# Reordering of the attention prologue across the four compute engines, with four QKV banks, a split input load and the bf16 identity built on another engine

A Trainium2 kernel in raw Bass, reviewed for correctness before it was run.

## The reference

~~~python
import numpy as np
import jax
import jax.numpy as jnp
def _softmax(x, axis=-1):
    return jax.nn.softmax(x, axis=axis)
def _gelu(x):
    return jax.nn.gelu(x, approximate=True)
def _silu(x):
    return jax.nn.silu(x)
def _sigmoid(x):
    return jax.nn.sigmoid(x)
def _layernorm(x, axis=-1, eps=1e-05):
    m = jnp.mean(x, axis=axis, keepdims=True)
    v = jnp.var(x, axis=axis, keepdims=True)
    return (x - m) / jnp.sqrt(v + eps)
def _scatter_add(tgt, idx, src, axis=0):
    return tgt.at[idx].add(src)
def _segment_sum(src, seg, n):
    return jax.ops.segment_sum(src, seg, n)
kernel_name = 'mk_hybrid_d1_jaxref_r8_80ab53'
def setup_inputs(seed: int=0):
    np.random.seed(seed)
    _w = jnp.asarray
    def _L0_attn_a_setup():
        import jax, jax.numpy as jnp
        import numpy as np
        D_MODEL = 128
        N_HEADS = 16
        HEAD_DIM = D_MODEL // N_HEADS
        ROPE_THETA = 10000.0
        EPS = 1e-06
        PAD_VAL = 1.0
        def _rope(x, cos, sin):
            x1 = x[..., 0::2]
            x2 = x[..., 1::2]
            r1 = x1 * cos - x2 * sin
            r2 = x1 * sin + x2 * cos
            return jnp.stack([r1, r2], axis=-1).reshape(x.shape)
        key = jax.random.key(seed)
        ks = jax.random.split(key, 5)
        w_scale = 1.0 / np.sqrt(D_MODEL)
        return {'x': jax.random.normal(ks[0], (4, 512, D_MODEL), jnp.float32), 'Wq': jax.random.normal(ks[1], (D_MODEL, D_MODEL), jnp.float32) * w_scale, 'Wk': jax.random.normal(ks[2], (D_MODEL, D_MODEL), jnp.float32) * w_scale, 'Wv': jax.random.normal(ks[3], (D_MODEL, D_MODEL), jnp.float32) * w_scale, 'Wo': jax.random.normal(ks[4], (D_MODEL, D_MODEL), jnp.float32) * w_scale}
    _L0_attn_a_in = _L0_attn_a_setup()
    def _L0_attn_b_setup():
        import jax, jax.numpy as jnp
        import numpy as np
        from jax import lax
        B, S, E, SD = (8, 512, 128, 8)
        def _reference_tuple_inner(x, W_in, b_in, W_g, b_g, W_out, b_out):
            embed_dim = W_in.shape[0]
            combined = jnp.einsum('bse,ec->bsc', x, W_in) + b_in
            embed = combined[..., :embed_dim]
            state_in = combined[..., embed_dim:]
            gate = jax.nn.sigmoid(jnp.einsum('bsc,cd->bsd', combined, W_g) + b_g)
            def step(state, gs):
                g, si = gs
                new = g * state + (1.0 - g) * si
                return (new, new)
            state0 = jnp.zeros((x.shape[0], state_in.shape[-1]), dtype=x.dtype)
            g_t = jnp.moveaxis(gate, 1, 0)
            si_t = jnp.moveaxis(state_in, 1, 0)
            final_state, states = lax.scan(step, state0, (g_t, si_t))
            states = jnp.moveaxis(states, 0, 1)
            out = jnp.einsum('bsc,cd->bsd', jnp.concatenate([embed, states], axis=-1), W_out) + b_out
            return (out, final_state)
        key = jax.random.key(seed)
        ks = jax.random.split(key, 4)
        x = jax.random.normal(ks[0], (B, S, E), dtype=jnp.float32)
        W_in = jax.random.normal(ks[1], (E, E + SD), dtype=jnp.float32) / np.sqrt(E)
        b_in = jnp.zeros((E + SD,), dtype=jnp.float32)
        W_g = jax.random.normal(ks[2], (E + SD, SD), dtype=jnp.float32) / np.sqrt(E + SD)
        b_g = jnp.zeros((SD,), dtype=jnp.float32)
        W_out = jax.random.normal(ks[3], (E + SD, E), dtype=jnp.float32) / np.sqrt(E + SD)
        b_out = jnp.zeros((E,), dtype=jnp.float32)
        return {'x': x, 'W_in': W_in, 'b_in': b_in, 'W_g': W_g, 'b_g': b_g, 'W_out': W_out, 'b_out': b_out}
    _L0_attn_b_in = _L0_attn_b_setup()
    def _L0_ffn_setup():
        import jax, jax.numpy as jnp
        import numpy as np
        E = 16
        K = 4
        G = 4
        TG = 2
        NS = 2
        H = 128
        I = 176
        SCALE = 1.0
        def _gate(x2d, gate_w, gate_bias):
            T = x2d.shape[0]
            logits = x2d.astype(jnp.float32) @ gate_w.astype(jnp.float32).T
            scores = jax.nn.sigmoid(logits)
            sfc = scores + gate_bias[None, :]
            grp = sfc.reshape(T, G, E // G)
            top2, _ = jax.lax.top_k(grp, 2)
            group_scores = top2.sum(-1)
            _, gidx = jax.lax.top_k(group_scores, TG)
            gmask = jnp.zeros((T, G), sfc.dtype).at[jnp.arange(T)[:, None], gidx].set(1.0)
            smask = jnp.repeat(gmask, E // G, axis=1) > 0
            tmp = jnp.where(smask, sfc, 0.0)
            _, topk_idx = jax.lax.top_k(tmp, K)
            topk_w = jnp.take_along_axis(scores, topk_idx, axis=1)
            topk_w = topk_w / (topk_w.sum(-1, keepdims=True) + 1e-20)
            return (topk_idx, topk_w * SCALE)
        key = jax.random.key(seed)
        ks = jax.random.split(key, 8)
        bound = 1.0 / np.sqrt(H)
        return {'hidden_states': jax.random.normal(ks[0], (1, 128, H), jnp.float32), 'gate_w': jax.random.uniform(ks[1], (E, H), jnp.float32, -bound, bound), 'gate_bias': jnp.zeros((E,), jnp.float32), 'gate_proj': jax.random.normal(ks[2], (E, I, H), jnp.float32) * 0.02, 'up_proj': jax.random.normal(ks[3], (E, I, H), jnp.float32) * 0.02, 'down_proj': jax.random.normal(ks[4], (E, H, I), jnp.float32) * 0.02, 'shared_gate_w': jax.random.normal(ks[5], (I * NS, H), jnp.float32) * 0.02, 'shared_up_w': jax.random.normal(ks[6], (I * NS, H), jnp.float32) * 0.02, 'shared_down_w': jax.random.normal(ks[7], (H, I * NS), jnp.float32) * 0.02}
    _L0_ffn_in = _L0_ffn_setup()
    _d = {'L0_attn_a_x': _L0_attn_a_in['x'], 'L0_attn_a_Wq': _L0_attn_a_in['Wq'], 'L0_attn_a_Wk': _L0_attn_a_in['Wk'], 'L0_attn_a_Wv': _L0_attn_a_in['Wv'], 'L0_attn_a_Wo': _L0_attn_a_in['Wo'], 'L0_attn_b_W_in': _L0_attn_b_in['W_in'], 'L0_attn_b_b_in': _L0_attn_b_in['b_in'], 'L0_attn_b_W_g': _L0_attn_b_in['W_g'], 'L0_attn_b_b_g': _L0_attn_b_in['b_g'], 'L0_attn_b_W_out': _L0_attn_b_in['W_out'], 'L0_attn_b_b_out': _L0_attn_b_in['b_out'], 'L0_ffn_gate_w': _L0_ffn_in['gate_w'], 'L0_ffn_gate_bias': _L0_ffn_in['gate_bias'], 'L0_ffn_gate_proj': _L0_ffn_in['gate_proj'], 'L0_ffn_up_proj': _L0_ffn_in['up_proj'], 'L0_ffn_down_proj': _L0_ffn_in['down_proj'], 'L0_ffn_shared_gate_w': _L0_ffn_in['shared_gate_w'], 'L0_ffn_shared_up_w': _L0_ffn_in['shared_up_w'], 'L0_ffn_shared_down_w': _L0_ffn_in['shared_down_w']}
    _x0 = _d['L0_attn_a_x']
    _d['L0_attn_a_x'] = jax.random.normal(jax.random.fold_in(jax.random.key(seed), 1), (2, 1024, 128), dtype=_x0.dtype)
    del _x0
    return _d
def reference(L0_attn_a_x, L0_attn_a_Wq, L0_attn_a_Wk, L0_attn_a_Wv, L0_attn_a_Wo, L0_attn_b_W_in, L0_attn_b_b_in, L0_attn_b_W_g, L0_attn_b_b_g, L0_attn_b_W_out, L0_attn_b_b_out, L0_ffn_gate_w, L0_ffn_gate_bias, L0_ffn_gate_proj, L0_ffn_up_proj, L0_ffn_down_proj, L0_ffn_shared_gate_w, L0_ffn_shared_up_w, L0_ffn_shared_down_w):
    def _L0_attn_a_ref(x, Wq, Wk, Wv, Wo):
        import jax, jax.numpy as jnp
        import numpy as np
        D_MODEL = 128
        N_HEADS = 16
        HEAD_DIM = D_MODEL // N_HEADS
        ROPE_THETA = 10000.0
        EPS = 1e-06
        PAD_VAL = 1.0
        def _rope(x, cos, sin):
            x1 = x[..., 0::2]
            x2 = x[..., 1::2]
            r1 = x1 * cos - x2 * sin
            r2 = x1 * sin + x2 * cos
            return jnp.stack([r1, r2], axis=-1).reshape(x.shape)
        B, S, D = x.shape
        def split_heads(t):
            return t.reshape(B, S, N_HEADS, HEAD_DIM).transpose(0, 2, 1, 3)
        q = split_heads(x @ Wq)
        k = split_heads(x @ Wk)
        v = split_heads(x @ Wv)
        freqs = 1.0 / ROPE_THETA ** (jnp.arange(0, HEAD_DIM, 2, dtype=jnp.float32) / HEAD_DIM)
        ang = jnp.arange(S, dtype=jnp.float32)[:, None] * freqs[None, :]
        cos = jnp.cos(ang)[None, None]
        sin = jnp.sin(ang)[None, None]
        q = _rope(q, cos, sin)
        k = _rope(k, cos, sin)
        q = jax.nn.relu(q)
        k = jax.nn.relu(k)
        v_pad = jnp.pad(v, ((0, 0), (0, 0), (0, 0), (0, 1)), constant_values=PAD_VAL)
        vk = jnp.einsum('bhke,bhkd->bhed', v_pad, k)
        num = jnp.einsum('bhed,bhld->bhle', vk, q)
        attn = num[..., :-1] / (num[..., -1:] + EPS)
        out = attn.transpose(0, 2, 1, 3).reshape(B, S, D)
        return out @ Wo
    def _L0_attn_b_ref(x, W_in, b_in, W_g, b_g, W_out, b_out):
        import jax, jax.numpy as jnp
        import numpy as np
        from jax import lax
        B, S, E, SD = (8, 512, 128, 8)
        def _reference_tuple_inner(x, W_in, b_in, W_g, b_g, W_out, b_out):
            embed_dim = W_in.shape[0]
            combined = jnp.einsum('bse,ec->bsc', x, W_in) + b_in
            embed = combined[..., :embed_dim]
            state_in = combined[..., embed_dim:]
            gate = jax.nn.sigmoid(jnp.einsum('bsc,cd->bsd', combined, W_g) + b_g)
            def step(state, gs):
                g, si = gs
                new = g * state + (1.0 - g) * si
                return (new, new)
            state0 = jnp.zeros((x.shape[0], state_in.shape[-1]), dtype=x.dtype)
            g_t = jnp.moveaxis(gate, 1, 0)
            si_t = jnp.moveaxis(state_in, 1, 0)
            final_state, states = lax.scan(step, state0, (g_t, si_t))
            states = jnp.moveaxis(states, 0, 1)
            out = jnp.einsum('bsc,cd->bsd', jnp.concatenate([embed, states], axis=-1), W_out) + b_out
            return (out, final_state)
        return _reference_tuple_inner(x, W_in, b_in, W_g, b_g, W_out, b_out)[0]
    def _L0_ffn_ref(hidden_states, gate_w, gate_bias, gate_proj, up_proj, down_proj, shared_gate_w, shared_up_w, shared_down_w):
        import jax, jax.numpy as jnp
        import numpy as np
        E = 16
        K = 4
        G = 4
        TG = 2
        NS = 2
        H = 128
        I = 176
        SCALE = 1.0
        def _gate(x2d, gate_w, gate_bias):
            T = x2d.shape[0]
            logits = x2d.astype(jnp.float32) @ gate_w.astype(jnp.float32).T
            scores = jax.nn.sigmoid(logits)
            sfc = scores + gate_bias[None, :]
            grp = sfc.reshape(T, G, E // G)
            top2, _ = jax.lax.top_k(grp, 2)
            group_scores = top2.sum(-1)
            _, gidx = jax.lax.top_k(group_scores, TG)
            gmask = jnp.zeros((T, G), sfc.dtype).at[jnp.arange(T)[:, None], gidx].set(1.0)
            smask = jnp.repeat(gmask, E // G, axis=1) > 0
            tmp = jnp.where(smask, sfc, 0.0)
            _, topk_idx = jax.lax.top_k(tmp, K)
            topk_w = jnp.take_along_axis(scores, topk_idx, axis=1)
            topk_w = topk_w / (topk_w.sum(-1, keepdims=True) + 1e-20)
            return (topk_idx, topk_w * SCALE)
        orig_shape = hidden_states.shape
        x = hidden_states.reshape(-1, H)
        topk_idx, topk_w = _gate(x, gate_w, gate_bias)
        combine_w = (jax.nn.one_hot(topk_idx, E, dtype=x.dtype) * topk_w[..., None]).sum(1)
        g = jnp.einsum('th,eih->tei', x, gate_proj)
        u = jnp.einsum('th,eih->tei', x, up_proj)
        act = jax.nn.silu(g) * u
        y = jnp.einsum('tei,ehi,te->th', act, down_proj, combine_w)
        sg = x @ shared_gate_w.T
        su = x @ shared_up_w.T
        y = y + jax.nn.silu(sg) * su @ shared_down_w.T
        return y.reshape(orig_shape)
    x = L0_attn_a_x
    x = x + _L0_attn_a_ref(_layernorm(x, axis=-1), L0_attn_a_Wq, L0_attn_a_Wk, L0_attn_a_Wv, L0_attn_a_Wo)
    x = x + _L0_ffn_ref(_layernorm(x, axis=-1), L0_ffn_gate_w, L0_ffn_gate_bias, L0_ffn_gate_proj, L0_ffn_up_proj, L0_ffn_down_proj, L0_ffn_shared_gate_w, L0_ffn_shared_up_w, L0_ffn_shared_down_w)
    x = x + _L0_attn_b_ref(_layernorm(x, axis=-1), L0_attn_b_W_in, L0_attn_b_b_in, L0_attn_b_W_g, L0_attn_b_b_g, L0_attn_b_W_out, L0_attn_b_b_out)
    x = x + _L0_ffn_ref(_layernorm(x, axis=-1), L0_ffn_gate_w, L0_ffn_gate_bias, L0_ffn_gate_proj, L0_ffn_up_proj, L0_ffn_down_proj, L0_ffn_shared_gate_w, L0_ffn_shared_up_w, L0_ffn_shared_down_w)
    return x
_drawn_inputs = setup_inputs
def setup_inputs(seed=0):
    import zlib
    import numpy as np
    out = dict(_drawn_inputs(seed))
    spreads = {'L0_attn_b_b_in': (0.0, 0.1),
     'L0_attn_b_b_g': (0.0, 0.8),
     'L0_attn_b_b_out': (0.0, 0.1),
     'L0_ffn_gate_bias': (0.0, 0.8)}
    factors = {'L0_ffn_gate_w': 8.0,
     'L0_ffn_gate_proj': 8.0,
     'L0_ffn_up_proj': 8.0,
     'L0_ffn_down_proj': 8.0,
     'L0_ffn_shared_gate_w': 4.155,
     'L0_ffn_shared_up_w': 4.111,
     'L0_ffn_shared_down_w': 4.161}
    for name, (base, spread) in spreads.items():
        noise = np.random.default_rng([zlib.crc32(name.encode()), seed]).standard_normal(out[name].shape)
        drawn = base * np.exp(spread * noise) if base else spread * noise
        out[name] = jnp.asarray(drawn.astype(out[name].dtype))
    for name, factor in factors.items():
        out[name] = (out[name] * factor).astype(out[name].dtype)
    return out
~~~

## The kernel before

This version passed the check below.

Parts that the change does not touch are left out, as marked.

~~~python
import concourse.bass as bass
from concourse import mybir
from contextlib import ExitStack
P = 128
BATCH, SEQ, D = 2, 1024, 128
TILES = BATCH * SEQ // P
BT = 4
BLK = BT * P
NBLK = TILES // BT
HEADS, HD = 16, 8
E, I, NS = 16, 176, 2
GROUPS, TOPG, TOPK = 4, 2, 4
GE = E // GROUPS
HALVES = 2
EH = E // HALVES
BAND = P // EH
HU = I // BAND
EU = HALVES * HU
SHARED = I * NS
UNITS = EU + -(-SHARED // P)
HID = UNITS * P
SHARED_AT = (0, HU + 1, 2 * HU + 2)
HALF_AT = (1, HU + 2)
SD = 8
KVW = D + HEADS
LN_EPS, DEN_EPS, TOPK_EPS = 1e-5, 1e-6, 1e-20
PARTS = 3
WCH = 5
PIECES = UNITS // WCH
RING = 3
LAG = 3
HBUF = 5
R_STATS, R_POW, R_Z, R_TURN, R_OUT, R_LO, R_LOGIT, R_SCORE, R_TURN_CW, R_CW_OUT = 0, 1, 3, 4, 5, 6, 6, 7, 22, 23
R_RANK = (8, 9, 10, 12, 13, 15, 16, 18, 19)
B_NUM, B_DEN, B_TURN, B_OUT, B_PROJ, B_SUM = 8, 9, 12, 13, 14, 15
M_TURN, M_SUM, M_STATS, M_POW, M_Z, M_TURN_Z, M_OUT = 0, 1, 2, 3, 5, 6, 7
M_EMB, M_EMB_OUT, M_GATE, M_SIG, M_SCAN, M_MIX, M_X = 8, 9, 11, 12, 14, 17, 18
Y_OUT = LAG - 1
O_TURN, O_SUM, O_TURN2, O_SUM2 = 0, 1, 6, 7
def hybrid_kernel(nc, A, out):
    f32, f32r, bf16 = mybir.dt.float32, mybir.dt.float32r, mybir.dt.bfloat16
    ALU, ACT, AX = mybir.AluOpType, mybir.ActivationFunctionType, mybir.AxisListType
    ds = bass.ds
    ctx = ExitStack()
    with ctx:
        def sb(name, shape, dt=f32):
            return ctx.enter_context(nc.sbuf_tensor(name, shape, dt))
        def sem(name):
            return ctx.enter_context(nc.semaphore(name))
# ... lines 50 to 121 left out
        cw_parts = sb("cw_parts", [P, BT, P], bf16)
        ident = sb("ident", [P, P])
        ident_bf = sb("ident_bf", [P, P], bf16)
        neg_half = sb("neg_half", [P, SEQ // P])
        class Norm:
            def __init__(self, name, n):
# ... lines 128 to 132 left out
                self.rstd = sb(f"{name}_rstd", [P, n])
                self.stats_ready, self.mv_ready = sem(f"{name}_stats_ready"), sem(f"{name}_mv_ready")
                self.vpe_ready, self.rstd_ready = sem(f"{name}_vpe_ready"), sem(f"{name}_rstd_ready")
                self.z_ready = sem(f"{name}_z_ready")
        attn_ln, route_ln, rec_ln = Norm("attn", SEQ // P), Norm("route", BT), Norm("rec", BT)
        ps = ctx.enter_context(nc.psum_tensor("ps", [P, 8, BLK], f32))
        PS_G, PS_U, PS_C, PS_Y, PS_A, PS_B = (0, 1), (2, 3), 4, 5, 6, 7
        def bank(b):
            return ps[:, b, :]
        def tiles(b):
            return ps[:, b, :].rearrange("p (t d) -> p t d", t=BT)
        psB_bf = ps[:, PS_B, 0:BLK // 2].bitcast(bf16)
        x_loaded, attn_loaded, const_loaded = sem("x_loaded"), sem("attn_loaded"), sem("const_loaded")
        piece_loaded = [sem(f"piece_loaded{i}") for i in range(RING)]
        piece_hi, piece_lo = sem("piece_hi"), sem("piece_lo")
        ident_zero, ident_ready = sem("ident_zero"), sem("ident_ready")
        z_turned, zT_ready, qkv_ready, rot_mul = sem("z_turned"), sem("zT_ready"), sem("qkv_ready"), sem("rot_mul")
        rot_ready, v_ready, qk_ready, kv_turned = sem("rot_ready"), sem("v_ready"), sem("qk_ready"), sem("kv_turned")
        qT_ready, kv_out, kv_summed, kv_ready = sem("qT_ready"), sem("kv_out"), sem("kv_summed"), sem("kv_ready")
        num_ready, den_ready, rden_ready, att_ready = sem("num_ready"), sem("den_ready"), sem("rden_ready"), sem("att_ready")
        att_turned, attT_ready, proj_ready, x_ready = sem("att_turned"), sem("attT_ready"), sem("proj_ready"), sem("x_ready")
        zr_turned, zrT_ready, xh_ready, xl_ready = sem("zr_turned"), sem("zrT_ready"), sem("xh_ready"), sem("xl_ready")
        logits_ready, scores_ready, route_step = sem("logits_ready"), sem("scores_ready"), sem("route_step")
        cw_split, cw_turned, routed = sem("cw_split"), sem("cw_turned"), sem("routed")
        g_ready, u_ready, c_ready = sem("g_ready"), sem("u_ready"), sem("c_ready")
        silu_ready, act_ready, hid_ready = sem("silu_ready"), sem("act_ready"), sem("hid_ready")
        hi_ready, lo_ready, down_done, y_out = sem("hi_ready"), sem("lo_ready"), sem("down_done"), sem("y_out")
        y_turned, xcur_ready, zm_turned, zmT_ready = sem("y_turned"), sem("xcur_ready"), sem("zm_turned"), sem("zmT_ready")
        emb_ps, embT_ready, siT_ready = sem("emb_ps"), sem("embT_ready"), sem("siT_ready")
        gate_ps, gT_ready, scan_step, mix_ready = sem("gate_ps"), sem("gT_ready"), sem("scan_step"), sem("mix_ready")
        out_ready, out_stored = sem("out_ready"), sem("out_stored")
        block = ctx.enter_context(nc.Block())
        ATTN_IN = ("w_qkv", "w_o", "head_mask", "cos", "sin")
        CONST_IN = ("w_route", "bias_route", "tile_inner", "thr_g", "lower_g", "expert_of", "b_in", "b_in_s",
                    "w_in", "w_g", "w_g_s", "b_g", "w_out", "w_out_s", "keep")
        place = {"w_qkv": w_qkv, "w_o": w_o, "head_mask": head_mask, "cos": cos_t, "sin": sin_t, "w_route": w_route,
                 "bias_route": bias_route, "tile_inner": tile_inner, "thr_g": thr_g, "lower_g": lower_g,
                 "expert_of": expert_of, "b_in": b_in, "b_in_s": b_in_s, "w_in": w_in, "w_g": w_g, "w_g_s": w_g_s,
                 "b_g": b_g, "w_out": w_out, "w_out_s": w_out_s, "keep": keep}
        ROUTE_STEPS, CW_SPLITS, MV_STEPS, SCAN_STEPS = 32, 2 * PARTS - 1, 6, 4
        FFN_BLOCKS = 2 * NBLK
        LAST_REC = NBLK + 1
        a_z, a_zT, a_bank = (z, zr, z, z), (zT, zrT, zT, zT), (0, 1, 0, 1)
        qkv_bank, q_bank, kv_bank = (2, 3), 4, 5
        def started(steps):
            return [steps, next(steps)]
        def beside(sides, u):
            for side in sides:
                while side[1] <= u:
                    side[1] = next(side[0], 2 * UNITS)
        def freed(p, u):
            return p * UNITS + u - 1 if u >= 2 else p * UNITS - u
        def product_done(p, u):
            w, through = (u - 2, p) if u >= 2 else (UNITS - 1 - u, p - 1)
            if w in SHARED_AT:
                return hid_ready, through * UNITS + w + 1
            return act_ready, through * EU + routed_units(w) + 1
        def routed_units(u):
            return u - sum(s < u for s in SHARED_AT)
        def attn_block(p):
            return p + 2
        def weight_piece(n):
            w, c = n % 3, n // 3
            return w, slice(c * WCH * P, (c + 1) * WCH * P)
        @block.sync
        def _(sp):
            sp.dma_start(x_tok[:, :, :], A["x"].rearrange("(t p) d -> p t d", p=P)).then_inc(x_loaded, 16)
            for name in ATTN_IN:
                sp.dma_start(place[name][:], A[name]).then_inc(attn_loaded, 16)
            for n in range(3 * PIECES):
                if n >= RING:
                    sp.wait_ge(piece_lo, n - RING + 1)
                w, cols = weight_piece(n)
                sp.dma_start(stage[:, n % RING, :], A[("gate_proj", "up_proj", "down_proj")[w]][:, cols])\
                    .then_inc(piece_loaded[n % RING], 16)
            for o in range(NBLK):
                sp.wait_ge(out_ready, o + 1)
                sp.dma_start(out.rearrange("(b t p) d -> b p t d", p=P, t=BT)[o], xcur[:, :, :]).then_inc(out_stored, 16)
            sp.wait_ge(out_stored, 16 * NBLK)
        @block.gpsimd
        def _(pool):
            nc.gpsimd.memset(ident[:, :], 0.0).then_inc(ident_zero, 1)
            nc.gpsimd.memset(neg_half[:, :], -0.5)
            nc.gpsimd.memset(v_pad[:, :, :], 1.0)
            nc.gpsimd.memset(cw_parts[:, :, :], 0.0)
            nc.gpsimd.memset(stT[:, :], 1.0)
            nc.gpsimd.memset(carry[:, :], 0.0)
            pool.wait_ge(ident_zero, 1)
            nc.gpsimd.affine_select(out=ident[:, :], in_=ident[:, :], compare_op=ALU.not_equal, fill=1.0,
                                    base=0, pattern=[[-1, P]], channel_multiplier=1).then_inc(ident_ready, 1)
            pool.wait_ge(ident_ready, 1)
            nc.gpsimd.tensor_copy(ident_bf[:, :], ident[:, :]).then_inc(ident_ready, 1)
            def rstd(ln, k):
                pool.wait_ge(ln.vpe_ready, k + 1)
                nc.gpsimd.tensor_tensor(ln.rstd[:, :], ln.vpe[:, :], neg_half[:, 0:ln.n], ALU.pow).then_inc(ln.rstd_ready, 1)
            def rotate(a, t):
                n = a * BT + t
                pool.wait_ge(rot_mul, 2 * n + 2)
                if n >= 2:
                    pool.wait_ge(qk_ready, n - 1)
                nc.gpsimd.tensor_tensor(rot[:, t % 2, :, 0, :], rot_a[:, t % 2, :, 0, :],
                                        rot_b[:, t % 2, :, 1, :], ALU.add)
                nc.gpsimd.tensor_tensor(rot[:, t % 2, :, 1, :], rot_a[:, t % 2, :, 1, :],
                                        rot_b[:, t % 2, :, 0, :], ALU.add).then_inc(rot_ready, 1)
            def weight_lo(n):
                w, cols = weight_piece(n)
                pool.wait_ge(piece_hi, n + 1)
                nc.gpsimd.tensor_tensor(W_lo[w][:, cols], stage[:, n % RING, :], W_hi[w][:, cols].bitcast(f32),
                                        ALU.subtract).then_inc(piece_lo, 1)
            def route(r, slot):
                yield R_POW
                rstd(route_ln, r)
                yield R_LO
                pool.wait_ge(xh_ready, r + 1)
                nc.gpsimd.tensor_tensor(xl[:, ds(slot * BLK, BLK)], zrT[:, :],
                                        xh[:, ds(slot * BLK, BLK)].bitcast(f32), ALU.subtract).then_inc(xl_ready, 1)
            def recur(m):
                yield M_POW
                rstd(rec_ln, m)
            def ffn(p, sides):
                for u in range(UNITS):
                    pool.wait_ge(hi_ready, p * UNITS + u + 1)
                    nc.gpsimd.tensor_tensor(hid_lo[:, u % HBUF, :], hid_sb[:, u % 2, :],
                                            hid_hi[:, u % HBUF, :].bitcast(f32), ALU.subtract).then_inc(lo_ready, 1)
                    beside(sides, u)
            rstd(attn_ln, 0)
            rstd(attn_ln, 1)
            for a in range(2):
                for t in range(BT):
                    rotate(a, t)
            r0 = started(route(0, 0))
            for n in range(3):
                weight_lo(n)
            for t in range(BT):
                rotate(2, t)
            weight_lo(3)
            beside([r0], R_POW)
            weight_lo(4)
            beside([r0], R_LO)
            for t in range(BT):
                rotate(3, t)
            for n in range(5, 3 * PIECES):
                weight_lo(n)
            ffn(0, [started(route(1, 1))])
            ffn(1, [started(route(2, 2))])
            with pool.Fori(2, LAST_REC + 1) as p:
                ffn(p, [started(route(p + 1, (p + 1) % NBLK)), started(recur(p - 2))])
            ffn(FFN_BLOCKS - 2, [started(route(FFN_BLOCKS - 1, NBLK - 1))])
            ffn(FFN_BLOCKS - 1, [])
        @block.scalar
        def _(act):
            for name in CONST_IN:
                act.dma_start(place[name][:], A[name]).then_inc(const_loaded, 16)
            def turned(a):
                act.wait_ge(z_turned, a + 1)
                nc.scalar.activation(a_zT[a][:, :], bank(a_bank[a]), ACT.Copy).then_inc(zT_ready, 1)
            def values(a, t):
                n = a * BT + t
                src = bank(qkv_bank[t % 2])
                if a and t == 0:
                    act.wait_ge(kv_turned, a)
                act.wait_ge(rot_mul, 2 * n + 2)
                nc.scalar.activation(v_pad[:, t, 0:D], src[:, 2 * D:3 * D], ACT.Copy).then_inc(v_ready, 1)
                act.wait_ge(rot_ready, n + 1)
                nc.scalar.activation(qk[:, t, :, :], rot[:, t % 2, :, :, :].rearrange("p a b d -> p a (b d)"),
                                     ACT.Relu).then_inc(qk_ready, 1)
            def queries(a):
                act.wait_ge(kv_turned, a + 1)
                nc.scalar.activation(qT[:, a * BLK:(a + 1) * BLK], bank(q_bank), ACT.Copy).then_inc(qT_ready, 1)
            def weight_hi(n):
                w, cols = weight_piece(n)
                act.wait_ge(piece_loaded[n % RING], 16 * (n // RING + 1))
                nc.scalar.activation(W_hi[w][:, cols], stage[:, n % RING, :], ACT.Copy).then_inc(piece_hi, 1)
            def attend(b, attT):
                yield B_OUT
                act.wait_ge(att_turned, b + 1)
                nc.scalar.activation(attT[:, :], bank(PS_A), ACT.Copy).then_inc(attT_ready, 1)
            def route(r, slot):
                yield R_OUT
                act.wait_ge(zr_turned, r + 1)
                nc.scalar.activation(zrT[:, :], bank(PS_B), ACT.Copy).then_inc(zrT_ready, 1)
                nc.scalar.activation(xh[:, ds(slot * BLK, BLK)], bank(PS_B), ACT.Copy).then_inc(xh_ready, 1)
                yield R_SCORE
                act.wait_ge(logits_ready, r + 1)
                nc.scalar.activation(scores[:, :, :].rearrange("p t e -> p (t e)"), ps[:, PS_B, 0:BT * E],
                                     ACT.Sigmoid).then_inc(scores_ready, 1)
                yield R_CW_OUT
                act.wait_ge(cw_turned, r + 1)
                act.wait_ge(xl_ready, r + 1)
                nc.scalar.activation(cwT[:, ds(slot * BLK, BLK)], psB_bf, ACT.Copy).then_inc(routed, 1)
            def y_copy(p, turned_before):
                act.wait_ge(down_done, p * UNITS)
                if turned_before:
                    act.wait_ge(y_turned, p - 1)
                nc.scalar.activation(yT[:, :], bank(PS_Y), ACT.Copy).then_inc(y_out, 1)
            def leave(p, turned_before=True):
                yield Y_OUT
                y_copy(p, turned_before)
            def recur(m):
                yield M_OUT
                act.wait_ge(zm_turned, m + 1)
                nc.scalar.activation(zT[:, :], bank(PS_A), ACT.Copy).then_inc(zmT_ready, 1)
                yield M_EMB_OUT
                act.wait_ge(emb_ps, m + 1)
                nc.scalar.activation(embT, bank(PS_A), ACT.Identity, bias=b_in[:, 0:1]).then_inc(embT_ready, 1)
                yield M_SIG
                act.wait_ge(gate_ps, m + 1)
                nc.scalar.activation(gT, ps[0:SD, PS_A, :], ACT.Sigmoid, bias=b_g[:, 0:1]).then_inc(gT_ready, 1)
            def hid_high(p, u, first):
                act.wait_ge(hid_ready, p * UNITS + u + 1)
                if not first or u >= HBUF:
                    act.wait_ge(down_done, p * UNITS + u + 1 - HBUF)
                nc.scalar.activation(hid_hi[:, u % HBUF, :], hid_sb[:, u % 2, :], ACT.Copy).then_inc(hi_ready, 1)
            def ffn(p, sides, first=False):
                for u in range(UNITS):
                    act.wait_ge(g_ready, p * UNITS + u + 1)
                    if not first or u >= 2:
                        act.wait_ge(*product_done(p, u))
                    nc.scalar.activation(silu_sb[:, u % 2, :], bank(PS_G[u % 2]), ACT.Silu).then_inc(silu_ready, 1)
                    if u >= 1:
                        hid_high(p, u - 1, first)
                    beside(sides, u)
                hid_high(p, UNITS - 1, first)
            act.wait_ge(ident_ready, 2)
            turned(0)
            turned(1)
            for a in range(2):
                for t in range(BT):
                    values(a, t)
                queries(a)
            r0, b0, b1 = started(route(0, 0)), started(attend(0, yT)), started(attend(1, yT))
            for n in range(3):
                weight_hi(n)
            turned(2)
            values(2, 0)
            values(2, 1)
            beside([b0], B_OUT)
            values(2, 2)
            values(2, 3)
            queries(2)
            weight_hi(3)
            turned(3)
            beside([r0], R_OUT)
            weight_hi(4)
            values(3, 0)
            values(3, 1)
            beside([r0], R_SCORE)
            values(3, 2)
            values(3, 3)
            queries(3)
            weight_hi(5)
            beside([b1], B_OUT)
            for n in range(6, 10):
                weight_hi(n)
            beside([r0], R_CW_OUT)
            for n in range(10, 3 * PIECES):
                weight_hi(n)
            act.wait_ge(const_loaded, 16 * len(CONST_IN))
            ffn(0, [started(route(1, 1)), started(attend(attn_block(0), zT))], first=True)
            ffn(1, [started(leave(1, False)), started(route(2, 2)), started(attend(attn_block(1), zT))])
            with act.Fori(2, LAST_REC + 1) as p:
                ffn(p, [started(leave(p)), started(route(p + 1, (p + 1) % NBLK)), started(recur(p - 2))])
            ffn(FFN_BLOCKS - 2, [started(leave(FFN_BLOCKS - 2)), started(route(FFN_BLOCKS - 1, NBLK - 1))])
# ... lines 396 to 398 left out
        def _(dve):
            def norm_stats(ln, k, src):
                for t in range(ln.n):
                    nc.vector.bn_stats(ln.stats[:, t, :], src(t)).then_inc(ln.stats_ready, 1)
                stats, mv = ln.stats, ln.mv
                dve.wait_ge(ln.stats_ready, ln.n * k + ln.n)
# ... lines 405 to 413 left out
                nc.vector.tensor_tensor(ln.vpe[:, :], mv[:, 3, :], mv[:, 4, :], ALU.add).then_inc(ln.vpe_ready, 1)
            def norm(ln, k, dst, src, t0=0):
                dve.wait_ge(ln.rstd_ready, k + 1)
                for t in range(BT):
                    nc.vector.tensor_scalar(dst[:, t, :], src(t), ln.mean[:, t0 + t:t0 + t + 1],
                                            ln.rstd[:, t0 + t:t0 + t + 1], ALU.subtract, ALU.mult).then_inc(ln.z_ready, 1)
            def tile_of(b):
                def src(t):
                    return x_tok[:, ds(b * BT + t, 1), :].rearrange("p t d -> p (t d)")
                return src
            def attn_stats(i):
                norm_stats(attn_ln, i, lambda t: x_tok[:, i * SEQ // P + t, :])
            def attn_norm(a):
                if a >= 2:
                    dve.wait_ge(z_turned, a if a == 3 else 1)
                norm(attn_ln, a // 2, a_z[a], lambda t: x_tok[:, a * BT + t, :], a % 2 * BT)
            def rotate(a, t):
                n, pos = a * BT + t, a % 2 * BT + t
                pst = ps[:, qkv_bank[t % 2], 0:2 * D].rearrange("p (a b d) -> p a b d", a=2, b=2)
                dve.wait_ge(qkv_ready, n + 1)
                if n >= 2:
                    dve.wait_ge(rot_ready, n - 1)
                nc.vector.tensor_tensor(
                    rot_a[:, t % 2].rearrange("p a b d -> p (a b) d"), pst.rearrange("p a b d -> p (a b) d"),
                    cos_t[:, pos:pos + 1, :].to_broadcast([P, 4, D // 2]), ALU.mult).then_inc(rot_mul, 1)
                nc.vector.tensor_tensor(
                    rot_b[:, t % 2], pst,
                    sin_t[:, pos:pos + 1, :, :].to_broadcast([P, 2, 2, D // 2]), ALU.mult).then_inc(rot_mul, 1)
            def sum_kv(a):
                dve.wait_ge(kv_turned, a + 1)
                if a % 2 == 0:
                    nc.vector.tensor_copy(kv_half[:, :], ps[:, kv_bank, 0:KVW]).then_inc(kv_out, 1)
                else:
                    i = a // 2
                    dve.wait_ge(kv_out, 2 * i + 1)
                    nc.vector.tensor_tensor(kv_sum[:, :], ps[:, kv_bank, 0:KVW], kv_half[:, :], ALU.add).then_inc(kv_out, 1)
                    dve.wait_ge(kv_out, 2 * i + 2)
                    nc.vector.tensor_tensor(kv[:, i, :], kv_sum[:, :], head_mask[:, :], ALU.mult).then_inc(kv_ready, 1)
            def attend(b):
                yield B_DEN
                dve.wait_ge(num_ready, b + 1)
                nc.vector.tensor_scalar(den[:, :], ps[:, PS_B, 0:BT * HEADS], DEN_EPS, None, ALU.add).then_inc(den_ready, 1)
                dve.wait_ge(den_ready, b + 1)
                nc.vector.reciprocal(rden[:, :], den[:, :]).then_inc(rden_ready, 1)
# ... lines 458 to 567 left out
            def recur(m):
# ... lines 569 to 571 left out
                dve.wait_ge(y_turned, m + 1)
                nc.vector.tensor_tensor(xcur[:, :, :], tiles(PS_A), x_tok[:, ds(m * BT, BT), :], ALU.add).then_inc(xcur_ready, 1)
                yield M_STATS
                dve.wait_ge(xcur_ready, m + 1)
# ... lines 576 to 579 left out
                dve.wait_ge(emb_ps, m + 1)
                nc.vector.tensor_scalar(siT, ps[0:SD, PS_B, :], b_in_s[:, 0:1], None, ALU.add).then_inc(siT_ready, 1)
                yield M_SCAN
                dve.wait_ge(gT_ready, m + 1)
# ... lines 584 to 592 left out
                dve.wait_ge(mix_ready, m + 1)
                nc.vector.tensor_tensor(x_tok[:, ds(m * BT, BT), :], tiles(PS_A), xcur[:, :, :], ALU.add).then_inc(x_ready, 1)
            def output(o, unit=O_SUM):
                yield unit
                dve.wait_ge(y_turned, NBLK + o + 1)
                if o:
                    dve.wait_ge(out_stored, 16 * o)
                nc.vector.tensor_tensor(xcur[:, :, :], tiles(PS_A), x_tok[:, o * BT:(o + 1) * BT, :], ALU.add)\
                    .then_inc(out_ready, 1)
            def ffn(p, sides, first=False):
                for u in range(UNITS):
                    n = p * UNITS + u
                    if u >= 1 and u - 1 not in SHARED_AT:
# ... lines 606 to 608 left out
                        if not first or u >= 3:
                            dve.wait_ge(lo_ready, freed(p, u - 1))
                        nc.vector.tensor_tensor(hid_sb[:, (u - 1) % 2, :], bank(PS_C), act_sb[:, (u - 1) % 2, :],
                                                ALU.mult).then_inc(hid_ready, 1)
                    dve.wait_ge(silu_ready, n + 1)
                    dve.wait_ge(u_ready, n + 1)
                    if u not in SHARED_AT:
                        if not first or u >= 2:
                            dve.wait_ge(hid_ready, freed(p, u))
                        dst, told = act_sb, act_ready
                    else:
                        if not first or u >= 2:
                            dve.wait_ge(lo_ready, freed(p, u))
                        dst, told = hid_sb, hid_ready
                    nc.vector.tensor_tensor(dst[:, u % 2, :], bank(PS_U[u % 2]), silu_sb[:, u % 2, :], ALU.mult).then_inc(told, 1)
                    beside(sides, u)
            dve.wait_ge(x_loaded, 16)
            attn_stats(0)
            attn_norm(0)
            attn_norm(1)
            attn_stats(1)
            dve.wait_ge(attn_loaded, 16 * len(ATTN_IN))
            for a in range(2):
                for t in range(BT):
                    rotate(a, t)
                sum_kv(a)
            r0, b0, b1 = started(route(0, 0)), started(attend(0)), started(attend(1))
            attn_norm(2)
            beside([b0], B_DEN)
            for t in range(BT):
                rotate(2, t)
            beside([b0], B_SUM)
            beside([r0], R_STATS)
            attn_norm(3)
            beside([r0], R_Z)
            sum_kv(2)
            for t in range(BT):
                rotate(3, t)
            sum_kv(3)
            dve.wait_ge(const_loaded, 16 * len(CONST_IN))
            dve.wait_ge(ident_ready, 2)
            beside([r0], R_RANK[2])
            beside([b1], B_DEN)
            beside([r0], R_RANK[-1])
            beside([b1], B_SUM)
            ffn(0, [started(route(1, 1)), started(attend(attn_block(0)))], first=True)
            ffn(1, [started(route(2, 2)), started(attend(attn_block(1)))])
            with dve.Fori(2, LAST_REC + 1) as p:
                ffn(p, [started(route(p + 1, (p + 1) % NBLK)), started(recur(p - 2))])
            ffn(FFN_BLOCKS - 2, [started(route(FFN_BLOCKS - 1, NBLK - 1)), started(output(0))])
            ffn(FFN_BLOCKS - 1, [started(output(1)), started(output(2, O_SUM2))])
            beside([started(output(3))], O_SUM)
        @block.tensor
        def _(pe):
            def turn(dst_bank, src):
                for t in range(BT):
                    last = nc.tensor.transpose(ps[:, dst_bank, t * P:(t + 1) * P], src(t), ident[:, :])
                return last
            def attn_turn(a):
                pe.wait_ge(attn_ln.z_ready, BT * (a + 1))
                turn(a_bank[a], lambda t: a_z[a][:, t, :]).then_inc(z_turned, 1)
            def attn_qkv(a, t):
                n = a * BT + t
                if t == 0:
                    pe.wait_ge(zT_ready, a + 1)
                if n >= 2:
                    pe.wait_ge(v_ready, n - 1)
                nc.tensor.matmul(ps[:, qkv_bank[t % 2], 0:3 * D], a_zT[a][:, t * P:(t + 1) * P], w_qkv[:, :],
                                 start=True, stop=True).then_inc(qkv_ready, 1)
            def attn_kv(a):
                pe.wait_ge(qk_ready, BT * (a + 1))
                if a:
                    pe.wait_ge(qT_ready, a)
                    if a % 2:
                        pe.wait_ge(kv_out, a // 2 * 2 + 1)
                    else:
                        pe.wait_ge(kv_ready, a // 2)
                for t in range(BT):
                    nc.tensor.transpose(ps[:, q_bank, t * P:(t + 1) * P], qk[:, t, 0, :], ident[:, :])
                for t in range(BT):
                    last = nc.tensor.matmul(ps[:, kv_bank, 0:KVW], qk[:, t, 1, :], v_pad[:, t, :],
                                            start=(t == 0), stop=(t == BT - 1))
                last.then_inc(kv_turned, 1)
            def attend(b, attT):
                yield B_NUM
                pe.wait_ge(qT_ready, b + 1)
                pe.wait_ge(kv_ready, b // 2 + 1)
# ... lines 696 to 698 left out
                for t in range(BT):
                    q_t = qT[:, (b * BT + t) * P:(b * BT + t + 1) * P]
                    nc.tensor.matmul(ps[:, PS_A, t * P:(t + 1) * P], q_t, kv[:, b // 2, 0:D], start=True, stop=True)
                    last = nc.tensor.matmul(ps[:, PS_B, t * HEADS:(t + 1) * HEADS], q_t, kv[:, b // 2, D:KVW],
                                            start=True, stop=True)
                last.then_inc(num_ready, 1)
# ... lines 705 to 733 left out
            def recur(m):
# ... lines 735 to 744 left out
                nc.tensor.matmul(bank(PS_A), w_in[:, 0:D], zT[:, :], start=True, stop=True)
                nc.tensor.matmul(ps[0:SD, PS_B, :], w_in[:, D:D + SD], zT[:, :], start=True, stop=True).then_inc(emb_ps, 1)
                yield M_GATE
                pe.wait_ge(embT_ready, m + 1)
                pe.wait_ge(siT_ready, m + 1)
                nc.tensor.matmul(ps[0:SD, PS_A, :], w_g[:, :], embT, start=True, stop=False)
                nc.tensor.matmul(ps[0:SD, PS_A, :], w_g_s[:, :], siT, start=False, stop=True).then_inc(gate_ps, 1)
                yield M_MIX
                pe.wait_ge(scan_step, SCAN_STEPS * (m + 1))
# ... lines 754 to 774 left out
            def ffn(p, slot, sides, first=False):
                blk = ds(slot * BLK, BLK)
                pe.wait_ge(xl_ready, p + 1)
                for u in range(UNITS):
                    cols = slice(u * P, (u + 1) * P)
                    if first and u % WCH == 0:
                        pe.wait_ge(piece_lo, 3 * (u // WCH + 1))
                    if not first or u >= 2:
                        pe.wait_ge(silu_ready, freed(p, u))
                    times(bank(PS_G[u % 2]), 0, cols, xh[:, blk], xl[:, blk], True, True).then_inc(g_ready, 1)
                    if u in HALF_AT:
                        half = HALF_AT.index(u)
                        if half == 0:
                            pe.wait_ge(routed, p + 1)
                        if half or not first:
                            pe.wait_ge(hid_ready, p * UNITS + u - 1 if half else p * UNITS - 1)
                        nc.tensor.matmul(bank(PS_C), expert_of[:, half * P:(half + 1) * P], cwT[:, blk],
                                         start=True, stop=True).then_inc(c_ready, 1)
                    if not first or u >= 2:
                        pe.wait_ge(*product_done(p, u))
                    times(bank(PS_U[u % 2]), 1, cols, xh[:, blk], xl[:, blk], True, True).then_inc(u_ready, 1)
                    if u == LAG and not first:
                        pe.wait_ge(y_out, p)
                    if u >= LAG or not first:
                        down((u - LAG) % UNITS, p * UNITS + u - LAG + 1)
                    beside(sides, u)
            pe.wait_ge(ident_ready, 2)
            attn_turn(0)
            attn_turn(1)
            pe.wait_ge(attn_loaded, 16 * len(ATTN_IN))
            for a in range(2):
                for t in range(BT):
                    attn_qkv(a, t)
                attn_kv(a)
            r0, b0, b1 = started(route(0, (den_ready, 2), first=True)), started(attend(0, yT)), started(attend(1, yT))
            beside([b0], B_NUM)
            attn_turn(2)
            attn_qkv(2, 0)
            attn_qkv(2, 1)
            beside([b0], B_TURN)
            attn_qkv(2, 2)
            attn_qkv(2, 3)
            beside([b0], B_PROJ)
            attn_kv(2)
            attn_turn(3)
            beside([r0], R_TURN)
            attn_qkv(3, 0)
            attn_qkv(3, 1)
            pe.wait_ge(const_loaded, 16 * len(CONST_IN))
            beside([r0], R_LOGIT)
            attn_qkv(3, 2)
            attn_qkv(3, 3)
            attn_kv(3)
            beside([b1], B_TURN)
            beside([r0], R_TURN_CW)
            beside([b1], B_PROJ)
            ffn(0, 0, [started(route(1, (den_ready, 3))), started(attend(attn_block(0), zT))], first=True)
            ffn(1, 1, [started(route(2, (den_ready, 4))), started(attend(attn_block(1), zT))])
            with pe.Fori(2, LAST_REC + 1) as p:
                ffn(p, p % NBLK, [started(route(p + 1, (siT_ready, p - 1))), started(recur(p - 2))])
            ffn(FFN_BLOCKS - 2, NBLK - 2, [started(route(FFN_BLOCKS - 1)), started(output(0))])
            ffn(FFN_BLOCKS - 1, NBLK - 1, [started(output(1)), started(output(2, O_TURN2))])
            for u in range(UNITS - LAG, UNITS):
                down(u, (FFN_BLOCKS - 1) * UNITS + u + 1)
            beside([started(output(3))], O_TURN)
def kernel(**inputs):
    import numpy as np
# ... lines 842 to 847 left out
    def units(routed, shared):
        halves = routed.reshape(HALVES, EH, HU, BAND, D).transpose(0, 2, 1, 3, 4).reshape(HALVES, HU * P, D)
        full = np.zeros((HID, D), np.float32)
        for half in range(HALVES):
            at = HALF_AT[half] * P
            full[at:at + HU * P] = halves[half]
        for i, u in enumerate(SHARED_AT):
            rows = shared[i * P:(i + 1) * P]
# ... lines 856 to 863 left out
    cos = np.tile(np.cos(ang).astype(np.float32), (1, HEADS)).reshape(SEQ // P, P, D // 2).transpose(1, 0, 2)
    sin = np.tile(np.sin(ang).astype(np.float32), (1, HEADS)).reshape(SEQ // P, P, D // 2).transpose(1, 0, 2)
# ... lines 866 to 899 left out
    for name, a in rows.items():
        a = np.ascontiguousarray(a)
        arrays[f"{name}_dram"] = a
        args[name] = nc.dram_tensor(f"{name}_dram", a.shape, _mybir.dt.from_np(a.dtype), kind="ExternalInput").ap()
    out = nc.dram_tensor("out_dram", (BATCH * SEQ, D), _mybir.dt.float32, kind="ExternalOutput").ap()
# ... lines 905 to 908 left out
~~~

## The change

The change shortens the start of the kernel, before the FFN loop. The input load is split per batch so that statistics on the first half start sooner, and the first two attention blocks rotate through four PSUM banks so that the QKV matmuls run further ahead. The bf16 identity moves from GpSimd to ScalarE. Rotations, routing steps, weight splits and the first two `attend` chains are interleaved more finely on the four compute engines to fill waiting time.

~~~diff
--- before.py
+++ after.py
@@ -141,9 +141,10 @@
             return ps[:, b, :]
         def tiles(b):
             return ps[:, b, :].rearrange("p (t d) -> p t d", t=BT)
         psB_bf = ps[:, PS_B, 0:BLK // 2].bitcast(bf16)
-        x_loaded, attn_loaded, const_loaded = sem("x_loaded"), sem("attn_loaded"), sem("const_loaded")
+        x_loaded = [sem(f"x_loaded{i}") for i in range(BATCH)]
+        attn_loaded, const_loaded = sem("attn_loaded"), sem("const_loaded")
         piece_loaded = [sem(f"piece_loaded{i}") for i in range(RING)]
         piece_hi, piece_lo = sem("piece_hi"), sem("piece_lo")
         ident_zero, ident_ready = sem("ident_zero"), sem("ident_ready")
         z_turned, zT_ready, qkv_ready, rot_mul = sem("z_turned"), sem("zT_ready"), sem("qkv_ready"), sem("rot_mul")
@@ -172,9 +173,9 @@
         ROUTE_STEPS, CW_SPLITS, MV_STEPS, SCAN_STEPS = 32, 2 * PARTS - 1, 6, 4
         FFN_BLOCKS = 2 * NBLK
         LAST_REC = NBLK + 1
         a_z, a_zT, a_bank = (z, zr, z, z), (zT, zrT, zT, zT), (0, 1, 0, 1)
-        qkv_bank, q_bank, kv_bank = (2, 3), 4, 5
+        qkv_banks, q_bank, kv_bank = ((2, 3, 6, 7), (2, 3, 6, 7), (2, 3, 2, 3), (2, 3, 2, 3)), 4, 5
         def started(steps):
             return [steps, next(steps)]
         def beside(sides, u):
             for side in sides:
@@ -195,9 +196,12 @@
             w, c = n % 3, n // 3
             return w, slice(c * WCH * P, (c + 1) * WCH * P)
         @block.sync
         def _(sp):
-            sp.dma_start(x_tok[:, :, :], A["x"].rearrange("(t p) d -> p t d", p=P)).then_inc(x_loaded, 16)
+            x_in = A["x"].rearrange("(t p) d -> p t d", p=P)
+            for i in range(BATCH):
+                half = slice(i * SEQ // P, (i + 1) * SEQ // P)
+                sp.dma_start(x_tok[:, half, :], x_in[:, half, :]).then_inc(x_loaded[i], 16)
             for name in ATTN_IN:
                 sp.dma_start(place[name][:], A[name]).then_inc(attn_loaded, 16)
             for n in range(3 * PIECES):
                 if n >= RING:
@@ -219,10 +223,8 @@
             nc.gpsimd.memset(carry[:, :], 0.0)
             pool.wait_ge(ident_zero, 1)
             nc.gpsimd.affine_select(out=ident[:, :], in_=ident[:, :], compare_op=ALU.not_equal, fill=1.0,
                                     base=0, pattern=[[-1, P]], channel_multiplier=1).then_inc(ident_ready, 1)
-            pool.wait_ge(ident_ready, 1)
-            nc.gpsimd.tensor_copy(ident_bf[:, :], ident[:, :]).then_inc(ident_ready, 1)
             def rstd(ln, k):
                 pool.wait_ge(ln.vpe_ready, k + 1)
                 nc.gpsimd.tensor_tensor(ln.rstd[:, :], ln.vpe[:, :], neg_half[:, 0:ln.n], ALU.pow).then_inc(ln.rstd_ready, 1)
             def rotate(a, t):
@@ -260,18 +262,23 @@
             for a in range(2):
                 for t in range(BT):
                     rotate(a, t)
             r0 = started(route(0, 0))
-            for n in range(3):
-                weight_lo(n)
-            for t in range(BT):
-                rotate(2, t)
+            weight_lo(0)
+            weight_lo(1)
+            rotate(2, 0)
+            rotate(2, 1)
+            beside([r0], R_POW)
+            rotate(2, 2)
+            rotate(2, 3)
+            weight_lo(2)
+            beside([r0], R_LO)
+            rotate(3, 0)
+            rotate(3, 1)
             weight_lo(3)
-            beside([r0], R_POW)
+            rotate(3, 2)
+            rotate(3, 3)
             weight_lo(4)
-            beside([r0], R_LO)
-            for t in range(BT):
-                rotate(3, t)
             for n in range(5, 3 * PIECES):
                 weight_lo(n)
             ffn(0, [started(route(1, 1))])
             ffn(1, [started(route(2, 2))])
@@ -287,9 +294,9 @@
                 act.wait_ge(z_turned, a + 1)
                 nc.scalar.activation(a_zT[a][:, :], bank(a_bank[a]), ACT.Copy).then_inc(zT_ready, 1)
             def values(a, t):
                 n = a * BT + t
-                src = bank(qkv_bank[t % 2])
+                src = bank(qkv_banks[a][t])
                 if a and t == 0:
                     act.wait_ge(kv_turned, a)
                 act.wait_ge(rot_mul, 2 * n + 2)
                 nc.scalar.activation(v_pad[:, t, 0:D], src[:, 2 * D:3 * D], ACT.Copy).then_inc(v_ready, 1)
@@ -352,38 +359,41 @@
                     if u >= 1:
                         hid_high(p, u - 1, first)
                     beside(sides, u)
                 hid_high(p, UNITS - 1, first)
-            act.wait_ge(ident_ready, 2)
+            act.wait_ge(ident_ready, 1)
+            nc.scalar.activation(ident_bf[:, :], ident[:, :], ACT.Copy).then_inc(ident_ready, 1)
             turned(0)
             turned(1)
-            for a in range(2):
-                for t in range(BT):
-                    values(a, t)
-                queries(a)
+            for t in range(BT):
+                values(0, t)
+            values(1, 0)
+            queries(0)
+            for t in range(1, BT):
+                values(1, t)
+            queries(1)
             r0, b0, b1 = started(route(0, 0)), started(attend(0, yT)), started(attend(1, yT))
-            for n in range(3):
-                weight_hi(n)
+            weight_hi(0)
             turned(2)
+            weight_hi(1)
             values(2, 0)
+            beside([b0], B_OUT)
             values(2, 1)
-            beside([b0], B_OUT)
             values(2, 2)
             values(2, 3)
             queries(2)
-            weight_hi(3)
+            weight_hi(2)
             turned(3)
             beside([r0], R_OUT)
-            weight_hi(4)
             values(3, 0)
             values(3, 1)
             beside([r0], R_SCORE)
+            weight_hi(3)
             values(3, 2)
             values(3, 3)
             queries(3)
-            weight_hi(5)
             beside([b1], B_OUT)
-            for n in range(6, 10):
+            for n in range(4, 10):
                 weight_hi(n)
             beside([r0], R_CW_OUT)
             for n in range(10, 3 * PIECES):
                 weight_hi(n)
@@ -428,9 +438,9 @@
                     dve.wait_ge(z_turned, a if a == 3 else 1)
                 norm(attn_ln, a // 2, a_z[a], lambda t: x_tok[:, a * BT + t, :], a % 2 * BT)
             def rotate(a, t):
                 n, pos = a * BT + t, a % 2 * BT + t
-                pst = ps[:, qkv_bank[t % 2], 0:2 * D].rearrange("p (a b d) -> p a b d", a=2, b=2)
+                pst = ps[:, qkv_banks[a][t], 0:2 * D].rearrange("p (a b d) -> p a b d", a=2, b=2)
                 dve.wait_ge(qkv_ready, n + 1)
                 if n >= 2:
                     dve.wait_ge(rot_ready, n - 1)
                 nc.vector.tensor_tensor(
@@ -621,35 +631,46 @@
                             dve.wait_ge(lo_ready, freed(p, u))
                         dst, told = hid_sb, hid_ready
                     nc.vector.tensor_tensor(dst[:, u % 2, :], bank(PS_U[u % 2]), silu_sb[:, u % 2, :], ALU.mult).then_inc(told, 1)
                     beside(sides, u)
-            dve.wait_ge(x_loaded, 16)
+            dve.wait_ge(x_loaded[0], 16)
             attn_stats(0)
             attn_norm(0)
             attn_norm(1)
+            dve.wait_ge(x_loaded[1], 16)
             attn_stats(1)
             dve.wait_ge(attn_loaded, 16 * len(ATTN_IN))
-            for a in range(2):
-                for t in range(BT):
-                    rotate(a, t)
-                sum_kv(a)
+            for t in range(BT):
+                rotate(0, t)
+            rotate(1, 0)
+            rotate(1, 1)
+            sum_kv(0)
+            rotate(1, 2)
+            rotate(1, 3)
+            attn_norm(2)
+            sum_kv(1)
             r0, b0, b1 = started(route(0, 0)), started(attend(0)), started(attend(1))
-            attn_norm(2)
             beside([b0], B_DEN)
-            for t in range(BT):
-                rotate(2, t)
+            rotate(2, 0)
+            rotate(2, 1)
             beside([b0], B_SUM)
             beside([r0], R_STATS)
+            rotate(2, 2)
+            rotate(2, 3)
+            beside([r0], R_Z)
             attn_norm(3)
-            beside([r0], R_Z)
             sum_kv(2)
-            for t in range(BT):
-                rotate(3, t)
-            sum_kv(3)
+            rotate(3, 0)
+            rotate(3, 1)
             dve.wait_ge(const_loaded, 16 * len(CONST_IN))
             dve.wait_ge(ident_ready, 2)
+            beside([r0], R_RANK[0])
+            rotate(3, 2)
+            rotate(3, 3)
             beside([r0], R_RANK[2])
             beside([b1], B_DEN)
+            beside([r0], R_RANK[4])
+            sum_kv(3)
             beside([r0], R_RANK[-1])
             beside([b1], B_SUM)
             ffn(0, [started(route(1, 1)), started(attend(attn_block(0)))], first=True)
             ffn(1, [started(route(2, 2)), started(attend(attn_block(1)))])
@@ -670,11 +691,11 @@
             def attn_qkv(a, t):
                 n = a * BT + t
                 if t == 0:
                     pe.wait_ge(zT_ready, a + 1)
-                if n >= 2:
-                    pe.wait_ge(v_ready, n - 1)
-                nc.tensor.matmul(ps[:, qkv_bank[t % 2], 0:3 * D], a_zT[a][:, t * P:(t + 1) * P], w_qkv[:, :],
+                if n >= BT:
+                    pe.wait_ge(v_ready, n - 3 if a < 2 else n - 1)
+                nc.tensor.matmul(ps[:, qkv_banks[a][t], 0:3 * D], a_zT[a][:, t * P:(t + 1) * P], w_qkv[:, :],
                                  start=True, stop=True).then_inc(qkv_ready, 1)
             def attn_kv(a):
                 pe.wait_ge(qk_ready, BT * (a + 1))
                 if a:
@@ -801,34 +822,37 @@
             pe.wait_ge(ident_ready, 2)
             attn_turn(0)
             attn_turn(1)
             pe.wait_ge(attn_loaded, 16 * len(ATTN_IN))
-            for a in range(2):
-                for t in range(BT):
-                    attn_qkv(a, t)
-                attn_kv(a)
+            for t in range(BT):
+                attn_qkv(0, t)
+            attn_qkv(1, 0)
+            attn_qkv(1, 1)
+            attn_kv(0)
+            attn_qkv(1, 2)
+            attn_qkv(1, 3)
+            attn_kv(1)
             r0, b0, b1 = started(route(0, (den_ready, 2), first=True)), started(attend(0, yT)), started(attend(1, yT))
             beside([b0], B_NUM)
             attn_turn(2)
             attn_qkv(2, 0)
             attn_qkv(2, 1)
-            beside([b0], B_TURN)
+            beside([b0], B_PROJ)
             attn_qkv(2, 2)
             attn_qkv(2, 3)
-            beside([b0], B_PROJ)
             attn_kv(2)
+            beside([r0], R_TURN)
             attn_turn(3)
-            beside([r0], R_TURN)
             attn_qkv(3, 0)
             attn_qkv(3, 1)
             pe.wait_ge(const_loaded, 16 * len(CONST_IN))
             beside([r0], R_LOGIT)
             attn_qkv(3, 2)
             attn_qkv(3, 3)
+            beside([b1], B_NUM)
             attn_kv(3)
-            beside([b1], B_TURN)
+            beside([b1], B_PROJ)
             beside([r0], R_TURN_CW)
-            beside([b1], B_PROJ)
             ffn(0, 0, [started(route(1, (den_ready, 3))), started(attend(attn_block(0), zT))], first=True)
             ffn(1, 1, [started(route(2, (den_ready, 4))), started(attend(attn_block(1), zT))])
             with pe.Fori(2, LAST_REC + 1) as p:
                 ffn(p, p % NBLK, [started(route(p + 1, (siT_ready, p - 1))), started(recur(p - 2))])
~~~

## The check

The check is the build for the chip, then a run in the instruction-level simulator with its race detector on. The run must end, and the outputs must be finite and agree with the reference within bounds. The ways it can end:

A. it passes
B. a data race: two accesses to the same memory (SBUF, PSUM or DRAM) that nothing orders, a PSUM bank conflict among them
C. a semaphore race: a wait that different increments can meet, or an increment or clear that is not ordered with a wait and can change what the wait sees
D. deadlock or hang: instructions wait on each other for ever, whether the build finds the cycle, the simulator stops, or the run times out
E. NaN or inf turns up in an output or on the way
F. wrong values: finite, but they differ from the reference by more than the check allows
G. a read of memory that was never written or still holds another tile's data, or an access out of bounds
H. the build refuses the kernel: no space, an operand or instruction that the hardware rules do not allow, or a check of the builder such as low-precision accumulation
I. the chip stops the program with an error

## The review, before the run

**QKV banks.** For a<2 the banks are 2, 3, 6, 7.
- n=4..7 wait `v_ready >= n - 3` (1..4), which is the `values` of n-4, the last user of that bank.
- For a>=2 the banks are 2, 3 and the wait is `n - 1`. n=10 needs 9, the `values` of n=8, and n=8 needs 7 where 5 would do.
- `values` waits `rot_mul, 2 * n + 2` before its copy, so VectorE's reads are covered too.

**Banks 6 and 7 passing to `attend(0)`.** PE has already waited `qk_ready` 8 in `attn_kv(1)`. That comes after ScalarE's last read of both banks. Safe.

**Input load.** Each half has its own semaphore, and VectorE waits for `x_loaded[1]` before `attn_stats(1)`. Safe.

**z, zr, zT, zrT.**
- `attn_norm(2)` waits `z_turned` 1 and `attn_norm(3)` waits 3.
- `turned(2)` and `turned(3)` wait on transposes that follow the earlier zT readers in PE order.
- Route's zr write follows `proj_ready` 1, later than `attn_turn(1)`. Safe.

**Deadlock walk.**
- `attn_kv(0)` needs `qk_ready` 4 and precedes `values(1, 0)`, which needs `kv_turned` 1.
- PE's `beside([b0], B_PROJ)` needs ScalarE's `B_OUT`, which sits behind `values(2, 0)`. That needs `qkv_ready` 9, already issued, through VectorE's `rotate(2, 0)`.
- `R_POW` on Pool precedes `rotate(2, 2)`. VectorE runs `R_STATS` before its own `rotate(2, 2)`.
- `weight_lo(3)` needs `piece_hi` 4, which ScalarE gives before `values(3, 2)`.
- `weight_hi(3)` needs the stage slot freed by `weight_lo(0)`.
- `attn_kv(3)` needs `kv_out` 3, given by `sum_kv(2)`. `sum_kv(3)` needs `kv_turned` 4, which does not depend on later VectorE work.
- No cycle found.

**ident_ready.** Pool gives 1. ScalarE waits for 1, then gives 2. PE and VectorE wait for 2, so the two increments are ordered. The memsets of `v_pad`, `cw_parts`, `stT` and `carry` precede `affine_select` on Pool, so they remain covered for the other engines.

**Least trusted: `neg_half` on Pool.** The deleted `pool.wait_ge(ident_ready, 1)` did more than order `ident` before its bf16 copy. It was Pool's only wait on a completion later than `memset(neg_half[:, :], -0.5)`, which carries no increment.
- The remaining `pool.wait_ge(ident_zero, 1)` covers only the first memset, which precedes `neg_half`.
- The next Pool wait is `ln.vpe_ready` >= 1 in `rstd(attn_ln, 0)`. The visible VectorE chain to it is `x_loaded[0]`, `bn_stats`, the mv steps, `vpe`. No Pool increment shows in it; a few of those lines are hidden.
- Pool then reads `neg_half[:, 0:ln.n]` in the pow with nothing but program order behind it.

The kernel does not rely on program order for a read after a write on the same engine. `ident_zero` is waited on across five intervening Pool memsets, and VectorE waits on its own `den_ready` and `kv_out`.

The Trainium skill's GPSIMD Engine Reference says that completion gates whatever waits on the semaphore and does not hold back the next Pool instruction. Its measured stale reads are across cores. Here each core reads partitions it wrote itself, so silicon is probably safe. A detector that orders same-engine dependences only through waits would still report the write and read of `neg_half`. The repair is an increment on that memset and a Pool wait before the first `rstd`, or the old wait restored.

**Numerics and build.** The identity copy to bf16 is exact, the arithmetic is unchanged, and one semaphore is added. Some route and attend lines are hidden, but the new PE order keeps `R_LOGIT` before b1's `B_NUM` and `B_NUM` before `R_TURN_CW`.

Chances: A 31%, B 58%, C 3%, D 4%, E 1%, F 1%, G 1%, H 1%, I 0%.

Forecast: B.

## The result

The version failed with a data race.

~~~text
RaceCondition: Single-core race (core 0)
READ(neg_half) without proper synchronization with prior op WRITE(neg_half) which is Pool instruction #6, but this READ is only synchronized with Pool instructions through #5.
Prior Instruction I-98 :  PL Memset out=[dt.float32@neg_half_set:[[8, 128], [1, 8]]] mode=Const constant=3204448256 
Current Instruction I-108 :  PL TensorTensor wait:S[attn_vpe_ready]>=1 out=[dt.float32@attn_rstd_set:[[8, 128], [1, 8]]] in=[dt.float32@attn_vpe_set:[[8, 128], [1, 8]], dt.float32@neg_half_set:[[8, 128], [1, 8]]] op=AluOpType.pow  update:S[attn_rstd_ready]++1
~~~

## The repair

A later version passed the same check. Against the failing version:

~~~diff
--- before.py
+++ after.py
@@ -251,18 +251,19 @@
             def recur(m):
                 yield M_POW
                 rstd(rec_ln, m)
             def ffn(p, sides):
                 for u in range(UNITS):
                     pool.wait_ge(hi_ready, p * UNITS + u + 1)
                     nc.gpsimd.tensor_tensor(hid_lo[:, u % HBUF, :], hid_sb[:, u % 2, :],
                                             hid_hi[:, u % HBUF, :].bitcast(f32), ALU.subtract).then_inc(lo_ready, 1)
                     beside(sides, u)
+            pool.wait_ge(ident_ready, 1)
             rstd(attn_ln, 0)
             rstd(attn_ln, 1)
             for a in range(2):
                 for t in range(BT):
                     rotate(a, t)
             r0 = started(route(0, 0))
             weight_lo(0)
             weight_lo(1)
             rotate(2, 0)
~~~

## Why

The fault came with the removal of two lines from the GpSimd block:

`pool.wait_ge(ident_ready, 1)`
`nc.gpsimd.tensor_copy(ident_bf[:, :], ident[:, :]).then_inc(ident_ready, 1)`

The copy moved to ScalarE, and the wait went with it. The wait had a second use. It was the only place near the start where Pool waited for something of its own that completes after `nc.gpsimd.memset(neg_half[:, :], -0.5)`.

In Pool's order after the change come the memset of `ident` (which increments `ident_zero`), then the memsets of `neg_half`, `v_pad`, `cw_parts`, `stT` and `carry`. None of the last five carries an increment. Then come `pool.wait_ge(ident_zero, 1)` and `affine_select`, which increments `ident_ready`. The next Pool instruction is the pow in `rstd(attn_ln, 0)`, which reads `neg_half[:, 0:ln.n]`.

By then Pool has waited on two things:

- `ident_zero` proves that the `ident` memset is complete. That is the instruction directly before the `neg_half` memset.
- `pool.wait_ge(ln.vpe_ready, k + 1)`, with k = 0, appears in the message as `wait:S[attn_vpe_ready]>=1`. That signal comes from VectorE, whose work up to it starts from `x_loaded[0]`.

The message agrees. It calls the write to `neg_half` Pool instruction #6 and says the read is synchronized only through #5. With the two memsets adjacent in the code, #5 fits the `ident` memset that `ident_zero` covers. The 8 columns in the message equal `SEQ // P`, the `n` of `attn_ln`. Some lines of `norm_stats` are left out above, but the message settles that the `vpe` chain brings no later Pool completion with it.

The repair adds one line, `pool.wait_ge(ident_ready, 1)`, before `rstd(attn_ln, 0)`. Only function definitions stand between the place of the deleted wait and this one, so Pool's instruction stream gets the old wait back, without the copy. `affine_select` follows all six memsets in Pool's queue. Once its increment has been seen, the `neg_half` write counts as complete, and every later `rstd` follows the same wait. The order is now stated by a semaphore, so this is a cure and not a way of hiding the report.

The second increment of `ident_ready` now comes from ScalarE, and only after ScalarE has itself waited for 1. Pool's wait for 1 is therefore met by `affine_select`.

The repair changes nothing else. The four QKV banks, the split input load, the identity copy on ScalarE and the new interleaving on the compute engines stayed as they were, and that version passed. None of them is itself the fault; the move of the identity copy matters only because the wait was deleted with it.

The runs do not settle whether an increment on the `neg_half` memset, with a wait on that, would pass as well: not run. They also do not show whether the unrepaired read would ever have returned stale data.

## On a chip

Probably only the checker objects, though nothing shown proves it. The Trainium skill's GPSIMD Engine Reference measures stale reads where one Q7 core reads partitions that a different core wrote in the preceding Pool instruction, while here both the memset and the pow cover the same 128 partitions, so each core reads its own, with several Pool instructions in between. That page does not promise that a core's own earlier write has landed before its next read, and no chip run is shown.

## The review in hindsight

The review was right in cause and in letter. The deciding step was to ask what the deleted wait covered besides the identity copy: "It was Pool's only wait on a completion later than `memset(neg_half[:, :], -0.5)`, which carries no increment." It then followed the two remaining waits, `ident_zero` and `ln.vpe_ready`, and saw nothing in either that reached that memset, which agrees with the message.

It also judged same-engine order by the kernel's own habit of waiting on its own results, such as `ident_zero` and `den_ready`, and so did not excuse the read because both instructions are on Pool. The second of the repairs it offered, the old wait restored, is the one that passed, placed before the first `rstd`. Its clearance of the banks, the input halves and `ident_ready` is borne out by that version passing with no change to them but one more wait on `ident_ready`.

## What to carry to other kernels

When a change moves an instruction to another engine and removes the wait in front of it, list every earlier write on the old engine that the wait also covered, above all writes with no increment of their own. Then find, on each engine, the first later reader and the first later writer of each such buffer and name the semaphore or explicit drain that now orders each. The race detector here did not accept program order on Pool for a write followed by a read, so check a reader on the same engine for a wait too.
